# A change to a kernel

A Trainium2 kernel in raw Bass. Each change is traced through the code before it is run; then its result is given, and at the end why.

## The inputs

The reference program's inputs, by name, type and shape:

~~~text
L0_attn_x: float32 [4, 512, 256]
L0_attn_wq: float32 [256, 256]
L0_attn_bq: float32 [256]
L0_attn_wk: float32 [256, 256]
L0_attn_bk: float32 [256]
L0_attn_wv: float32 [256, 256]
L0_attn_bv: float32 [256]
L0_attn_wg: float32 [256, 256]
L0_attn_bg: float32 [256]
L0_attn_wo: float32 [256, 256]
L0_attn_bo: float32 [256]
L0_attn_gn_w: float32 [256]
L0_attn_gn_b: float32 [256]
L0_attn_gamma: float32 [16]
L0_ffn_gate_kernel: float32 [256, 8]
L0_ffn_w0_kernel: float32 [8, 256, 512]
L0_ffn_w1_kernel: float32 [8, 256, 512]
L0_ffn_wo_kernel: float32 [8, 512, 256]
L0_c: float32 [4, 256]
L0_wmod: float32 [256, 1536]
~~~

## The kernel

This version passes the check below. Parts that the changes do not touch are left out, as marked.

~~~python
from contextlib import ExitStack
# ... lines 2 to 7 stand in the diff
ACT = mybir.ActivationFunctionType
AX = mybir.AxisListType
P = 128
B, S, D = 4, 512, 256
H, DH = 16, 16
FT = D // P
HPT = H // FT
NC = S // P
NTOK = B * S
E, F = 8, 512
KF = F // P
TOPK = 2
EPS = 1e-5
COMB, TOK, BAT, ROW = D, D + E, D + E + 1, D + E + 2
META = ROW - D
REGION = NTOK + P
PAD_ROW = E * REGION
N_TILES = (NTOK * TOPK + E * (P - 1)) // P
EARLY = 10
assert EARLY <= ((B - 1) * S * TOPK - E * (P - 1)) // P
WE = FT * F * 2 + KF * D
# ... lines 29 to 41 left out
    def bank(self, name):
        return self.banks[self.names.index(name) % 2]
    def filled(self, b, name):
        return self.round(b, name) * len(self.names) + (self.names.index(name) + 1)
    def drains(self, b, name):
        return self.count(self.round(b, name), self.names.index(name))
    def count(self, r, i):
        w = self.who[i]
        return self.drained[w], r * self.who.count(w) + (CREDIT + self.who[:i + 1].count(w))
    def free(self, b, name):
        i, r = self.names.index(name), self.round(b, name)
        if i >= 2:
            return self.count(r, i - 2)
        w = self.who[i - 2]
        return self.drained[w], r * self.who.count(w) + (CREDIT - (1 - i))
def adaln_block(nc, x, wq, bq, wk, bk, wv, bv, wg, bg, wo, bo, gn_w, gn_b, gamma,
# ... lines 58 to 64 stand in the diff
        ctx.enter_context(nc.allow_non_contiguous_dma(reason="small vectors"))
        routed = nc.dram_tensor("routed", [PAD_ROW + P, ROW], F32, kind="Internal").ap()
        gb_dram = nc.dram_tensor("gb_dram", [B, D], F32, kind="Internal").ap()
        gsc_dram = nc.dram_tensor("gsc_dram", [B, 3 * D], F32, kind="Internal").ap()
        xs = sb("xs", [P, B * NC, D])
        wq_s, wk_s, wv_s, wg_s, wo_s = (sb(n, [P, FT, D]) for n in ("wq_s", "wk_s", "wv_s", "wg_s", "wo_s"))
        gate_s = sb("gate_s", [P, FT, E])
        we = sb("we", [P, E, WE])
        wmod_s = we[:, E - 1, :].rearrange("p (k n) -> p k n", k=FT)
        siluT = sb("siluT", [P, FT, B])
        bq_s, bk_s, bg_s, bgh_s, gnw_s, gnb_s, gcol = (
            sb(n, [P, FT]) for n in ("bq_s", "bk_s", "bg_s", "bgh_s", "gnw_s", "gnb_s", "gcol"))
        bv_bc, bo_bc = sb("bv_bc", [P, D]), sb("bo_bc", [P, D])
        gam_bc = sb("gam_bc", [P, H])
        ident, tri, ones, blk, blkavg = (sb(n, [P, P]) for n in ("ident", "tri", "ones", "blk", "blkavg"))
        hmask = sb("hmask", [P, HPT])
# ... lines 81 to 93 left out
        xn = sb("xn", [P, NC, D])
        hT = sb("hT", [P, FT, S])
        qT, kT, qd = sb("qT", [P, FT, S]), sb("kT", [P, FT, S]), sb("qd", [P, FT, S])
        qx = sb("qx", [P, FT, HPT * P])
        vx = sb("vx", [P, NC, 2 * D])
        kd = xn
# ... lines 100 to 102 left out
        stt = xn[:, NC - 1, :].rearrange("p (k n) -> p k n", k=FT)
# ... lines 104 to 111 left out
        spare = we[0:B, E - 2, :]
        modrow = spare[:, 0:4 * D]
        msgn, mmag = (spare[:, (4 + 2 * u) * D:(6 + 2 * u) * D].rearrange("b (m d) -> b m d", m=2) for u in range(2))
        zeros = h2[:, 0, 0:P]
        c_s, c_t = kT[0:B, 0, 0:D], kT[0:B, 1, 0:D]
        lg, mx, ix = sb("lg", [P, NC, E]), sb("mx", [P, NC, 8]), sb("ix", [P, NC, 8], U32)
        ixf, oh, msk, cmb = (sb("ixf", [P, NC, 2]), sb("oh", [P, 2, NC, E]), sb("msk", [P, NC, E]),
                             sb("cmb", [P, 2, NC, E]))
        vd, vt, pk = sb("vd", [P, NC]), sb("vt", [P, NC]), sb("pk", [P, 2, NC])
        carry = sb("carry", [P, NC + 1, E])
        pos, posk, posf = sb("pos", [P, NC, E]), sb("posk", [P, 2, NC, E]), sb("posf", [P, 2, NC])
        idx = sb("idx", [P, 2, NC], I32)
        cnt, cnti, tls, stc, enc, bas = (sb("cnt", [E, 1]), sb("cnti", [E, 1], I32), sb("tls", [E, 1]),
                                         sb("stc", [E, 1]), sb("enc", [E, 1]), sb("bas", [E, 1]))
        ecol_i, ecol, tile_i, tile_f = (sb("ecol_i", [E, 1], I32), sb("ecol", [E, 1]),
                                        sb("tile_i", [E, N_TILES], I32), sb("tile_f", [E, N_TILES]))
        ge, ine, row0 = (hT[0:E, 0, 64 * u:64 * u + N_TILES] for u in range(3))
        tab = hT[0:E, 1, 0:2 * N_TILES].rearrange("e (a n) -> e a n", a=2)
        tabi = [sb(f"tabi{u}", [1, 2, N_TILES], I32) for u in range(2)]
# ... lines 131 to 137 stand in the diff
        ey = [wg_s[:, u, :] for u in range(2)]
        gbr = [wv_s[:, u, :] for u in range(2)]
        meta = [sb(f"meta{u}", [P, META]) for u in range(4)]
        ps = [ctx.enter_context(nc.psum_tensor(f"ps{i}", [P, 512], F32)) for i in range(8)]
        ret = [ps[0], ps[1]]
        sc = [ps[2], ps[3]]
        up_ps = [[ps[2], ps[3]], [ps[0], ps[1]]]
        down_ps = ps[6][:, 0:D]
        table_ps = ps[7][:, D:2 * D]
        front = Ring(FRONT, [ps[4], ps[5]], sem("front_full"), {"act": sem("front_act"), "dve": sem("front_dve")})
        tail = Ring(TAIL, [ps[6], ps[7]], sem("tail_full"), {"act": sem("tail_act"), "dve": sem("tail_dve")},
                    LATER)
        def sems(names):
            return [sem(n) for n in names.split()]
        c_in, wmod_in, small_in, w_in, wo_in, we_in, gsc_in = sems("c_in wmod_in small_in w_in wo_in we_in gsc_in")
        x_in = sems("x_in0 x_in1 x_in2 x_in3")
        const_zero, const_ready, tmpl_ready, dve_const = sems("const_zero const_ready tmpl_ready dve_const")
        setup_chain, ln1_chain, front_chain, tail_chain, table_chain = sems(
            "setup_chain ln1_chain front_chain tail_chain table_chain")
        tanh_c, silu_ready, setup_pe, modT_ready, modrow_ready, bgh_ready, setup_done = sems(
            "tanh_c silu_ready setup_pe modT_ready modrow_ready bgh_ready setup_done")
        gb_out, gsc_out, tmpl_out = sems("gb_out gsc_out tmpl_out")
        var1, rstd1, shift1, xn_ready, qd_ready, qx_pool, qx_act, z_ready = sems(
            "var1 rstd1 shift1 xn_ready qd_ready qx_pool qx_act z_ready")
        scored, masked, pv_done, state_up = sems("scored masked pv_done state_up")
        gn_stat, gn_full, gn_dev, grstd, gn_ab, ro_ready, prod_ready = sems(
            "gn_stat gn_full gn_dev grstd gn_ab ro_ready prod_ready")
        x2_out, x2_last, var2, rstd2, h2n_ready, h2m_ready, h2_ready, row_ready = sems(
            "x2_out x2_last var2 rstd2 h2n_ready h2m_ready h2_ready row_ready")
        vd_ready, vt_ready, msk_ready, idx_ready, scattered, h2_free = sems(
            "vd_ready vt_ready msk_ready idx_ready scattered h2_free")
        pad_ready, pad_early, pad_out, tls_ready, table_pe, tab_ready = sems(
            "pad_ready pad_early pad_out tls_ready table_pe tab_ready")
# ... lines 171 to 177 stand in the diff
            if isinstance(i, int):
                return i // 2 + 1
            return loop_loads[0] + s // 2 + 1
        def gbr_value(i, s):
            return gbr_in[s % 2], 16 * row_loads(i, s)
        loop_loads = [None]
        def run_steps(eng, step, first=0):
# ... lines 185 to 198 stand in the diff
            base = [list(d) for d in ap.ap]
            return bass.AP(ap.tensor, ap.offset, [base[0], [4 * DH, pairs], [3 * DH, 2], [1, DH]])
        x_v = x.rearrange("b (t p) d -> b p t d", p=P)
        out_v = out[0:NTOK, :].rearrange("(b t p) d -> b p t d", p=P, t=NC)
        wk_v = lambda w: w.rearrange("(k p) n -> p k n", p=P)
        col = lambda v: v.rearrange("(k p) -> p k", p=P)
        wmod_v = wk_v(wmod)
        we_v = [(0, w0, FT, F), (FT * F, w1, FT, F), (2 * FT * F, wo_e, KF, D)]
        w0e = lambda e, k: we[:, e, k * F:(k + 1) * F]
        def tail_bank(b, name):
            return ps[7] if isinstance(b, int) and b == B - 1 and name in LATER else tail.bank(name)
        def wait(eng, pair):
            eng.wait_ge(pair[0], pair[1])
        def settle(eng, pairs, passed):
            for s, v in pairs:
                eng.wait_ge(s, v)
            eng.sem_inc(passed, 1)
        def tile_of_x(i):
            return xs[:, bass.ds(i, 1), :].rearrange("p a d -> p (a d)")
        def grp(b, n):
            return b * (4 * NC) + n
        block = ctx.enter_context(nc.Block())
        @block.sync
        def _(sp):
            def load_x(b):
                sp.dma_start(xs[:, b * NC:(b + 1) * NC, :], x_v[b]).then_inc(x_in[b], 16)
            def load_expert(e):
                for o, w, k, n in we_v:
                    sp.dma_start(we[:, e, o:o + k * n].rearrange("p (k n) -> p k n", k=k),
                                 w[e].rearrange("(k p) n -> p k n", p=P)).then_inc(we_in, 16)
# ... lines 229 to 251 left out
            def store_x(b, done_sem):
                wait(sp, tail.drains(b, "wo23"))
                sp.dma_start(out_v[bass.ds(b, 1)].rearrange("b p t d -> p (b t) d"),
                             xs[:, bass.ds(b * NC, NC), :]).then_inc(done_sem, 16)
            with sp.Fori(0, B - 1) as b:
                store_x(b, x2_out)
            def load_rows(i, s):
                r = sp.value_load(table(i)[0:1, 0, bass.ds(i, 1)], min_val=0, max_val=PAD_ROW)
                sp.wait_ge(row_used, i + 1)
                sp.dma_start(rows[s % 2], routed[bass.ds(r, P), :]).then_inc(row_in[s % 2], 16)
            sp.wait_ge(tab_ready, 2)
            sp.wait_ge(h2_free, B)
            for i in range(EARLY):
# ... lines 265 to 267 left out
                if i == 7:
                    sp.wait_ge(pad_ready, 1)
                    for e in range(E):
                        r = sp.value_load(padi[0:1, e:e + 1], min_val=0, max_val=PAD_ROW - P)
                        sp.dma_start(routed[bass.ds(r, P), :], tmpl[:, :]).then_inc(pad_out, 16)
            sp.wait_ge(tab_ready, 4)
# ... lines 274 to 276 left out
            loads = (N_TILES - EARLY) // 4
            with sp.Fori(0, loads) as j:
                for s in range(EARLY, EARLY + 4):
                    load_rows(4 * j + s, s)
            for i in range(EARLY + 4 * loads, N_TILES):
# ... lines 282 to 285 left out
            sp.wait_ge(added, 16 * N_TILES)
        @block.gpsimd
        def _(pool):
            g = nc.gpsimd
            for t, value in ((ident[:, :], 0.0), (tri[:, :], 1.0), (blk[:, :], 1.0), (hmask[:, :], 1.0),
                             (tmpl[:, :], 0.0)):
                last = g.memset(t, value)
            last.then_inc(const_zero, 1)
# ... lines 294 to 314 left out
            g.iota(tile_i[:, :], [[1, N_TILES]], base=0, channel_multiplier=0).then_inc(const_ready, 1)
            g.iota(tmpl[:, TOK:TOK + 1].bitcast(I32), [[0, 1]], base=NTOK, channel_multiplier=1).then_inc(tmpl_ready, 1)
            def power(out_, in_, n, done):
                g.tensor_tensor(out_, in_, mhalf[:, 0:n], ALU.pow).then_inc(done, 1)
            def expand_q(b, c):
                if c == 0:
                    wait(pool, front.drains(b, "q0"))
                pool.wait_ge(scored, grp(b, 4 + 4 * (c - 1) + 2))
                q = qT[:, 0, c * P:(c + 1) * P].unsqueeze(1).broadcast_to([P, HPT, P])
# ... lines 324 to 328 left out
            def modulate(b):
# ... lines 330 to 333 left out
                g.tensor_tensor(hv, hv, gsc[:, bass.ds(b, 1), 2 * D:3 * D].broadcast_to([P, NC, D]),
                                ALU.mult).then_inc(h2m_ready, 1)
                pool.wait_ge(h2m_ready, b + 1)
                g.tensor_tensor(hv, hv, gsc[:, bass.ds(b, 1), D:2 * D].broadcast_to([P, NC, D]),
                                ALU.add).then_inc(h2_ready, 1)
            def scatter(b, tiles):
                if 0 in tiles:
                    settle(pool, [(idx_ready, b + 1), (row_ready, b + 1)], pool_passed)
                for t in tiles:
                    for k in range(TOPK):
                        g.indirect_dma_start(routed, bass.IndirectOffsetOnAxis(ap=idx[:, k, t:t + 1], axis=0),
                                             h2[:, t, :], None).then_inc(scattered, 16)
# ... lines 346 to 354 left out
            pool.wait_ge(var1, 2)
            power(rs1[:, NC:B * NC], ve1[:, NC:B * NC], (B - 1) * NC, rstd1)
            for c in range(1, NC):
                expand_q(0, c)
            pool.wait_ge(gsc_in, 16)
            with pool.Fori(0, B - 1) as b:
                group_power(b)
                expand_q(b + 1, 0)
                modulate(b)
                expand_q(b + 1, 1)
                expand_q(b + 1, 2)
                expand_q(b + 1, 3)
                scatter(b, range(NC))
                scatter_done(b)
            def fetch_gb(i, s):
# ... lines 370 to 375 stand in the diff
                if not first:
                    pool.wait_ge(added, 16 * i)
                    pool.sem_inc(added_ok, 1)
                settle(pool, [(y_done, i + 3)], pool_passed)
# ... lines 380 to 399 stand in the diff
            for i in range(EARLY + 4 * loops, N_TILES):
                add_rows(i, i, last=i == N_TILES - 1)
        @block.scalar
        def _(act):
            a = nc.scalar
            act.wait_ge(c_in, 16)
            a.activation(c_t, c_s, ACT.Tanh, scale=0.5).then_inc(tanh_c, 1)
            for s, v in ((bq_s, bq), (bk_s, bk), (bg_s, bg), (gnw_s, gn_w), (gnb_s, gn_b)):
                act.dma_start(s[:, :], col(v)).then_inc(small_in, 16)
            act.dma_start(bv_bc[:, :], bv.partition_broadcast(P)).then_inc(small_in, 16)
            act.dma_start(bo_bc[:, :], bo.partition_broadcast(P)).then_inc(small_in, 16)
            act.dma_start(gam_bc[:, :], gamma.partition_broadcast(P)).then_inc(small_in, 16)
            for ft in range(FT):
                act.dma_start(gcol[:, ft:ft + 1], gamma[ft * HPT:(ft + 1) * HPT].unsqueeze(1).unsqueeze(2)
                              .broadcast_to([HPT, DH, 1])).then_inc(small_in, 16)
            def normed(b):
                for t in range(NC):
                    i = NC * b + t
                    a.activation(xn[:, t, :], tile_of_x(i), ACT.Identity, scale=rs1[:, bass.ds(i, 1)],
                                 bias=nmr1[:, bass.ds(i, 1)]).then_inc(xn_ready, 1)
            def features(b):
                for ft in range(FT):
                    act.wait_ge(front.full, front.filled(b, f"hT{ft}"))
                    a.activation(hT[:, ft, :], front.bank(f"hT{ft}")[:, :], ACT.Identity,
                                 scale=ca1T[:, ft, bass.ds(b, 1)], bias=saT[:, ft, bass.ds(b, 1)])\
                        .then_inc(front.drained["act"], 1)
            def bias(b, n, dst, vec, tiles=range(FT)):
                for ft in tiles:
                    act.wait_ge(front.full, front.filled(b, f"{n}{ft}"))
                    a.activation(dst[:, ft, :], front.bank(f"{n}{ft}")[:, :], ACT.Identity,
# ... lines 430 to 437 left out
            def expand_q(b, c):
                if c == 0:
                    wait(act, front.drains(b, "q1"))
                act.wait_ge(scored, grp(b, 4 + 4 * (c - 1) + 4))
                for h in range(HPT):
                    a.activation(qx[:, 1, h * P:(h + 1) * P], qT[:, 1, c * P:(c + 1) * P], ACT.Copy,
# ... lines 444 to 449 left out
            def h2_features(b):
                for ft in range(FT):
                    act.wait_ge(tail.full, tail.filled(b, f"h2T{ft}"))
                    a.copy(h2T[:, ft, :], tail_bank(b, f"h2T{ft}")[:, :]).then_inc(tail.drained["act"], 1)
# ... lines 454 to 465 left out
            bias(0, "q", qT, bq_s)
            bias(0, "k", kT, bk_s)
# ... lines 468 to 474 left out
            with act.Fori(0, B - 1) as b:
# ... lines 476 to 479 left out
                bias(b + 1, "q", qT, bq_s)
                bias(b + 1, "k", kT, bk_s, [0])
                group_normed(b)
                bias(b + 1, "k", kT, bk_s, [1])
                act.wait_ge(prod_ready, 2 * b + 2)
                gate(b + 1)
                expand_q(b + 1, 0)
                expand_q(b + 1, 1)
                h2_features(b)
                top_tanh(b)
                expand_q(b + 1, 2)
            b = B - 1
            expand_q(b, 3)
            act.sem_inc(it_act, 1)
            def turn_back(i, s):
                act.wait_ge(it_full, i + 3)
                act.wait_ge(dn_full, i + 1)
                a.copy(eit[s % 2], ps[5][:, :].rearrange("p (k n) -> p k n", k=KF)).then_inc(it_act, 1)
            def tanh_part(i, s):
# ... lines 499 to 509 stand in the diff
                if i == 2:
                    h2_features(b)
                if i == 3:
                    top_tanh(b)
            run_steps(act, act_step, first=4)
        @block.vector
        def _(dve):
            v = nc.vector
            class Chain:
                def __init__(self, s, per):
                    self.s, self.per, self.k = s, per, 0
                def start(self, b):
                    self.b, self.k = b, 0
                def inc(self, ins):
                    ins.then_inc(self.s, 1)
# ... lines 525 to 541 left out
            setup.inc(v.memset(vx[:, :, :], 0.0))
# ... lines 543 to 549 left out
            v.tensor_copy(siluT[:, :, :], ps[4][:, 0:FT * B].rearrange("p (k b) -> p k b", k=FT))\
                .then_inc(silu_ready, 1)
            def norm_stats(chain, first, n, tiles, st, mv, ve, ready, between=None):
                for t in range(n):
                    chain.inc(v.bn_stats(st[:, tiles + t, :], tile_of_x(first + t)))
                if between is not None:
                    between()
                if isinstance(first, int):
                    chain.wait()
                else:
                    settle(dve, [chain.value()], dve_passed)
# ... lines 561 to 573 left out
            modT = ps[5][:, 0:2 * FT * B].rearrange("p (k b) -> p k b", b=B)
# ... lines 575 to 579 left out
            setup.inc(v.tensor_copy(modrow[:, 0:512], ps[2][0:B, :]))
            setup.link(v.tensor_copy(modrow[:, 512:1024], ps[3][0:B, :]))
# ... lines 582 to 615 left out
            def decay_q(b):
                for ft in range(FT):
                    wait(dve, front.drains(b, f"q{ft}"))
                    v.tensor_tensor(qd[:, ft, :].rearrange("p (c n) -> p c n", c=NC),
                                    qT[:, ft, :].rearrange("p (c n) -> p c n", c=NC),
# ... lines 621 to 628 left out
            def rows_v(b, n, t0):
                dve.wait_ge(front.full, front.filled(b, n))
                for t in range(2):
                    ins = v.tensor_tensor(heads(vx[:, t0 + t, :], H // 2),
# ... lines 633 to 645 left out
            def chunk_dve(b, c, between={}):
                if c < NC - 1:
                    n = f"st{c}"
                    dve.wait_ge(tail.full, tail.filled(b, n))
                    if c == 2 and isinstance(b, int) and b == 0:
                        dve.sem_inc(tail.drained["dve"], 1)
                    dst = stt if c else state
                    v.tensor_tensor(dst[:, :, :], tail.bank(n)[:, 0:D].rearrange("p (k n) -> p k n", k=FT),
# ... lines 654 to 663 left out
                for g in range(4):
                    n = 4 * c + g
                    dve.wait_ge(scored, grp(b, n) + (4 + 1))
                    dve.wait_ge(pv_done, grp(b, n) + 1)
# ... lines 668 to 670 left out
                    for step in between.get(g, ()):
                        step()
            def group_norm(b, between=None):
                tl.start(b)
                settle(dve, [(pv_done, grp(b, 4 * NC) + 4)], dve_passed)
                for ft in range(FT):
                    tl.inc(v.bn_stats(gst[:, ft, :], ret[ft][:, :]))
                settle(dve, [tl.value()], dve_passed)
                tl.inc(v.bn_aggr(gmv[:, 0, :], gst[:, 0, :]))
                v.bn_aggr(gmv[:, 1, :], gst[:, 1, :]).then_inc(gn_stat, 1)
                dve.wait_ge(gn_full, b + 1)
                gb_ = tail.bank("gn")
                tl.link(v.tensor_copy(gav[:, :, :], gb_[:, 0:2 * FT].rearrange("p (k m) -> p k m", k=FT)))
                tl.link(v.tensor_tensor(gd[:, :], gmv[:, :, 0], gav[:, :, 0], ALU.subtract))
                v.tensor_tensor(gd2[:, :], gd[:, :], gd[:, :], ALU.mult).then_inc(gn_dev, 1)
                dve.wait_ge(tail.full, tail.filled(b, "gn"))
                v.scalar_tensor_tensor(out=gve[:, :], in0=gb_[:, 8:8 + FT], scalar=EPS, in1=gav[:, :, 1],
                                       op0=ALU.add, op1=ALU.add).then_inc(tail.drained["dve"], 1)
                if between is not None:
                    between()
                dve.wait_ge(grstd, b + 1)
                tl.link(v.scalar_tensor_tensor(out=gA[:, :], in0=grs[:, :], scalar=0.5, in1=gnw_s[:, :],
                                               op0=ALU.mult, op1=ALU.mult))
                tl.link(v.tensor_tensor(gt[:, :], gav[:, :, 0], gA[:, :], ALU.mult))
                v.tensor_tensor(gB[:, :], gnb_s[:, :], gt[:, :], ALU.subtract).then_inc(gn_ab, 1)
# ... lines 696 to 701 left out
            def attention_out(b):
                for n, t0 in (("wo01", 0), ("wo23", 2)):
# ... lines 704 to 706 left out
                    tl.link(v.tensor_tensor(att, att, gsc[:, bass.ds(b, 1), 0:D].broadcast_to([P, 2, D]), ALU.mult))
                    xv = xs[:, bass.ds(NC * b + t0, 2), :]
                    v.tensor_tensor(xv, xv, att, ALU.add).then_inc(tail.drained["dve"], 1)
            def second_stats(b, between=None):
                settle(dve, [tail.drains(b, "wo23")], dve_passed)
                norm_stats(tl, NC * b, NC, 0, st2, mv2, ve2, var2, between)
            def second_norm(b):
                dve.wait_ge(rstd2, b + 1)
                dve.wait_ge(h2_free, b + 1)
                for t in range(NC):
                    v.tensor_scalar(h2[:, t, 0:D], tile_of_x(NC * b + t), mv2[:, t, 0:1], rs2[:, t:t + 1],
                                    ALU.subtract, ALU.mult).then_inc(h2n_ready, 1)
# ... lines 719 to 722 left out
            def choose_top(b):
                settle(dve, [tail.drains(b, "logits")], dve_passed)
# ... lines 725 to 727 left out
                v.tensor_tensor(vd[:, :], mx[:, :, 0], mx[:, :, 1], ALU.subtract).then_inc(vd_ready, 1)
# ... lines 729 to 738 left out
            def choose_weights(b):
                tl.inc(v.tensor_copy(h2[:, :, TOK:TOK + 1].rearrange("p t a -> p (t a)").bitcast(I32),
                                     tokid[:, bass.ds(NC * b, NC)]))
                tl.inc(v.tensor_copy(h2[:, :, BAT:BAT + 1].rearrange("p t a -> p (t a)").bitcast(I32),
                                     batid[:, bass.ds(NC * b, NC)]))
# ... lines 744 to 771 left out
            def chunks_0_to_2(b, before=None):
                if before is None:
# ... lines 774 to 794 left out
            with dve.Fori(0, B - 1) as b:
                chunk_dve(b, 3)
                group_norm(b)
# ... lines 798 to 809 left out
            def tiles_of_experts(rnd):
# ... lines 811 to 813 left out
                else:
                    tb.link(v.memset(done[:, :], 0.0))
                    v.tensor_scalar(base0[:, :], ecol[:, :], float(REGION), float(-PAD_ROW), ALU.mult, ALU.add)\
                        .then_inc(pad_early, 1)
            def tiles_before(rnd):
# ... lines 819 to 822 left out
                v.tensor_tensor(tls[:, :], tlf[:, :], done[:, :], ALU.subtract).then_inc(tls_ready, 1)
            def tile_columns(rnd):
                dve.wait_ge(table_pe, 3 * rnd + 2)
                dve.wait_ge(tls_ready, 2 * rnd + 1)
                tb.link(v.tensor_scalar(stc[:, :], table_ps[0:E, 1:2], float(EARLY * rnd), None, ALU.add))
# ... lines 828 to 831 left out
                tb.link(v.scalar_tensor_tensor(out=bas[:, :], in0=done[:, :], scalar=float(P), in1=bas[:, :],
# ... lines 833 to 836 left out
                if not rnd:
                    tb.link(v.tensor_scalar(done[:, :], stc[:, :], -1.0, float(EARLY), ALU.mult, ALU.add))
                    tb.link(v.scalar_tensor_tensor(out=done[:, :], in0=done[:, :], scalar=0.0, in1=tls[:, :],
                                                   op0=ALU.max, op1=ALU.min))
                tb.link(v.tensor_tensor(tab[:, 0, :], row0, ine, ALU.mult))
                v.tensor_scalar(tab[:, 1, :], ine, ecol[:, 0:1], None, ALU.mult).then_inc(tls_ready, 1)
            def table_rows(rnd):
                dve.wait_ge(table_pe, 3 * rnd + 3)
                if rnd:
                    tb.link(v.tensor_copy(tabi[1][:, :, 0:EARLY], tabi[0][:, :, 0:EARLY]))
                lo, hi = (EARLY, N_TILES) if rnd else (0, EARLY)
                v.tensor_scalar(tabi[rnd][:, 0, lo:hi], table_ps[0:1, 128 + lo:128 + hi], float(PAD_ROW), None,
                                ALU.add).then_inc(tab_ready, 1)
                v.tensor_copy(tabi[rnd][:, 1, lo:hi], table_ps[0:1, 128 + N_TILES + lo:128 + N_TILES + hi])\
                    .then_inc(tab_ready, 1)
# ... lines 852 to 858 stand in the diff
                dve.wait_ge(th_done, i + 1)
                v.scalar_tensor_tensor(out=eth[s % 2], in0=eth[s % 2], scalar=1.0, in1=up_ps[s % 2][0][:, :],
                                       op0=ALU.add, op1=ALU.mult).then_inc(in_done, 1)
            def hidden(i, s):
                dve.wait_ge(up1_full, i + 1)
                dve.wait_ge(in_done, 2 * i + 5)
                dve.wait_ge(it_full, i + 1)
                v.tensor_tensor(ein[s % 2], eth[s % 2], up_ps[s % 2][1][:, :], ALU.mult).then_inc(in_done, 1)
            def weighted(i, s):
                e = dve.value_load(table(i)[0:1, 1, bass.ds(i, 1)], min_val=0, max_val=E - 1)
                dve.wait_ge(dn_full, i + 3)
                wait(dve, gbr_value(i, s))
                dve.wait_ge(added_ok, i + 3)
# ... lines 872 to 877 stand in the diff
                    hidden(i - 1, s - 1)
                if not (const and not 0 <= i - 2 < N_TILES):
                    weighted(i - 2, s - 2)
                if not (const and not 0 <= i + 1 < N_TILES):
# ... lines 882 to 887 stand in the diff
            dve.sem_inc(y_done, 2)
# ... lines 889 to 904 stand in the diff
                dve_step(i, i)
                if i == 3:
                    take_logits(b)
                    choose_top(b)
                    choose_places(b)
                    choose_weights(b)
                    dve.sem_inc(tail.drained["dve"], 1)
                elif i == 4:
                    places(b)
                    rows_of_tokens(b)
                    tiles_of_experts(1)
                elif i == 5:
                    tiles_before(1)
                elif i == 6:
                    tile_columns(1)
# ... lines 920 to 923 left out
        def _(pe):
            mm, tr = nc.tensor.matmul, nc.tensor.transpose
            pe.wait_ge(silu_ready, 1)
            pe.wait_ge(const_ready, CONSTS)
            for k in range(FT):
                last = tr(ps[4][:, k * B:(k + 1) * B], c_t[:, k * P:(k + 1) * P], ident[0:B, 0:B])
            last.then_inc(setup_pe, 1)
            pe.wait_ge(silu_ready, 2)
            pe.wait_ge(wmod_in, 16)
            for m in range(2 * FT):
                for k in range(FT):
                    last = mm(ps[5][:, m * B:(m + 1) * B], wmod_s[:, k, m * P:(m + 1) * P], siluT[:, k, :],
                              start=k == 0, stop=k == FT - 1)
            last.then_inc(setup_pe, 1)
            pe.sem_inc(scored, 4)
            pe.sem_inc(pv_done, 4)
            pe.wait_ge(modT_ready, 2)
            def turn_x(b):
                for ft in range(FT):
# ... lines 943 to 946 left out
                    for t in range(NC):
                        last = tr(front.bank(n)[:, t * P:(t + 1) * P], xn[:, t, ft * P:(ft + 1) * P], ident[:, :])
                    last.then_inc(front.full, 1)
            def project(b, w, s, tiles=range(FT), between=None):
                for ft in tiles:
                    n = f"{w}{ft}"
                    wait(pe, front.free(b, n))
                    for k in range(FT):
                        if k and between is not None:
                            between()
                        last = mm(front.bank(n)[:, :], s[:, k, ft * P:(ft + 1) * P], hT[:, k, :],
                                  start=k == 0, stop=k == FT - 1)
                    last.then_inc(front.full, 1)
            def rows_k(b):
                wait(pe, front.drains(b, "k1"))
                for n, c0, m in (("kd01", 0, 2), ("kd2", 2, 1)):
                    wait(pe, front.free(b, n))
                    for c in range(m):
                        for ft in range(FT):
                            last = tr(front.bank(n)[:, c * D + ft * P:c * D + (ft + 1) * P],
                                      kT[:, ft, (c0 + c) * P:(c0 + c + 1) * P], ident[:, :])
                    last.then_inc(front.full, 1)
            def rows_v(b, n, t0):
                wait(pe, front.free(b, n))
                for t in range(2):
                    for k in range(FT):
                        last = mm(front.bank(n)[:, t * D:(t + 1) * D], hT[:, k, (t0 + t) * P:(t0 + t + 1) * P],
                                  wv_s[:, k, :], start=k == 0, stop=k == FT - 1)
                last.then_inc(front.full, 1)
            def chunk_pe(b, c, between=None):
# ... lines 977 to 981 left out
                else:
                    if c == 1:
                        wait(pe, tail.drains(b, "st0"))
                        if isinstance(b, int) and b == 0:
# ... lines 986 to 988 left out
                    if c == 2:
                        wait(pe, front.drains(b, "v23"))
                        if isinstance(b, int) and b == 0:
                            pe.sem_inc(tail.full, 1)
                    for ft in range(FT):
                        mm(ret[ft][:, cs], state[:, ft, :], qd[:, ft, cs], start=True, stop=False,
                           skip_group_check=True)
                if c < NC - 1:
                    n = f"st{c}"
                    wait(pe, tail.free(b, n))
                    for ft in range(FT):
                        last = mm(tail.bank(n)[:, ft * P:(ft + 1) * P], kd[:, c, ft * P:(ft + 1) * P],
                                  heads(vx[:, c, ft * D:(ft + 1) * D], HPT // 2), start=True, stop=True)
                    last.then_inc(tail.full, 1)
                for g in range(4):
# ... lines 1004 to 1008 left out
                    pe.wait_ge(masked, grp(b, n) + 1)
                    mm(sc[n % 2][:, :], kT[:, ft, cs], qx[:, ft, (g % 2) * 512:(g % 2 + 1) * 512],
                       start=True, stop=True).then_inc(scored, 1)
                if between is not None:
                    between()
                for g in range(4):
                    n, ft = 4 * c + g, g // 2
                    pe.wait_ge(masked, grp(b, n) + (1 + 2))
                    for i in range(4):
                        j, q = (4 * (g % 2) + i) // 2, i % 2
                        at = ft * D + j * 4 * DH + q * 2 * DH
                        last = mm(ret[ft][32 * j:32 * j + 32, cs], vx[:, c, at:at + 2 * DH],
                                  sm[:, g, i * P:(i + 1) * P], start=c == 0 and q == 0, stop=q == 1,
                                  skip_group_check=True)
                    last.then_inc(pv_done, 1)
            def average(b):
                pe.wait_ge(gn_stat, b + 1)
                wait(pe, tail.free(b, "gn"))
                mm(tail.bank("gn")[:, 0:2 * FT], blkavg[:, :], gmv[:, :, :].rearrange("p k m -> p (k m)"),
                   start=True, stop=True).then_inc(gn_full, 1)
            def average_dev(b):
                pe.wait_ge(gn_dev, b + 1)
                mm(tail.bank("gn")[:, 8:8 + FT], blkavg[:, :], gd2[:, :], start=True, stop=True)\
                    .then_inc(tail.full, 1)
            def out_rows(b):
                pe.wait_ge(prod_ready, 2 * b + 2)
                for n, t0 in (("wo01", 0), ("wo23", 2)):
                    wait(pe, tail.free(b, n))
                    for t in range(2):
                        for k in range(FT):
                            last = mm(tail.bank(n)[:, t * D:(t + 1) * D], ro[:, k, (t0 + t) * P:(t0 + t + 1) * P],
                                      wo_s[:, k, :], start=k == 0, stop=k == FT - 1)
                    last.then_inc(tail.full, 1)
            def turn_h2(b):
                pe.wait_ge(h2_ready, b + 1)
                for ft in range(FT):
                    n = f"h2T{ft}"
                    wait(pe, tail.free(b, n))
                    if isinstance(b, int) and b == B - 1 and ft:
                        wait(pe, tail.drains(b, "h2T0"))
                    for t in range(NC):
                        last = tr(tail_bank(b, f"h2T{ft}")[:, t * P:(t + 1) * P], h2[:, t, ft * P:(ft + 1) * P], ident[:, :])
                    last.then_inc(tail.full, 1)
            def router(b):
                wait(pe, tail.free(b, "logits"))
                wait(pe, tail.drains(b, "h2T1"))
                for t in range(NC):
                    for k in range(FT):
                        last = mm(tail_bank(b, "logits")[:, t * E:(t + 1) * E], h2T[:, k, t * P:(t + 1) * P],
                                  gate_s[:, k, :], start=k == 0, stop=k == FT - 1)
                last.then_inc(tail.full, 1)
            def rank(b):
# ... lines 1061 to 1063 left out
                mm(tail_bank(b, "rank")[:, 0:NC * E], tri[:, :], mv, start=True, stop=True)
                mm(tail_bank(b, "rank")[:, 64:64 + NC * E], ones[:, :], mv, start=True, stop=True).then_inc(tail.full, 1)
            turn_x(0)
            for m in range(2):
                for k in range(FT):
                    last = mm(ps[2 + m][0:B, :], siluT[:, k, :], wmod_s[:, k, 512 * (m + 1):512 * (m + 2)],
                              start=k == 0, stop=k == FT - 1)
            last.then_inc(setup_pe, 1)
# ... lines 1072 to 1085 left out
            with pe.Fori(0, B - 1) as b:
                chunk_pe(b, 3, between=lambda: turn_x(b + 1))
# ... lines 1088 to 1090 left out
                project(b + 1, "q", wq_s, [1], between=lambda: average_dev(b))
# ... lines 1092 to 1100 left out
                chunk_pe(b + 1, 1, between=lambda: router(b))
                chunk_pe(b + 1, 2, between=lambda: rank(b))
            def counts(rnd):
                if rnd:
                    pe.wait_ge(pad_ready, 1)
                else:
                    pe.wait_ge(pad_early, 1)
                mm(table_ps[0:E, 0:1], carry[:, 0, :], ident[:, 0:1], start=True, stop=True).then_inc(table_pe, 1)
            def firsts(rnd):
                pe.wait_ge(tls_ready, 2 * rnd + 1)
                mm(table_ps[0:E, 1:2], tri[0:E, 0:E], tls[:, :], start=True, stop=True).then_inc(table_pe, 1)
            def fold(rnd):
                pe.wait_ge(tls_ready, 2 * rnd + 2)
                mm(table_ps[0:1, 128:128 + 2 * N_TILES], ones[0:E, 0:1], tab[:, :, :].rearrange("e a n -> e (a n)"),
                   start=True, stop=True).then_inc(table_pe, 1)
            def weights(e, o, n):
                return we[:, bass.ds(e, 1), o:o + n].rearrange("p a n -> p (a n)")
            def turn_rows(i, s):
                pe.wait_ge(row_in[s % 2], 16 * row_loads(i, s))
                if not (isinstance(i, int) and i < 1):
                    pe.wait_ge(rt_dve, i)
# ... lines 1122 to 1131 stand in the diff
                pe.wait_ge(it_act, i + 1)
                for k in range(KF):
                    last = tr(ps[5][:, k * P:(k + 1) * P], ein[s % 2][:, k * P:(k + 1) * P], ident[:, :])
                last.then_inc(it_full, 1)
            def down(i, s):
                e = pe.value_load(table(i)[0:1, 1, bass.ds(i, 1)], min_val=0, max_val=E - 1)
                pe.wait_ge(it_act, i + 2)
                pe.wait_ge(y_done, i + 2)
                for k in range(KF):
                    last = mm(down_ps, eit[s % 2][:, k, :], weights(e, 2 * FT * F + k * D, D),
                              start=k == 0, stop=k == KF - 1)
                last.then_inc(dn_full, 1)
            def pe_step(i, s, between=None, before_down=None):
                const = isinstance(i, int)
# ... lines 1146 to 1155 stand in the diff
                    turn_hidden(i - 1, s - 1)
# ... lines 1157 to 1163 stand in the diff
                    down(i - 1, s - 1)
            b = B - 1
            counts(0)
            chunk_pe(b, 3, between=lambda: firsts(0))
            fold(0)
            pe.wait_ge(tab_ready, 2)
            pe.wait_ge(we_in, 16 * 3 * E)
            pe.sem_inc(it_full, 2)
            pe.sem_inc(dn_full, 2)
            average(b)
            average_dev(b)
            turn_rows(0, 0)
            pe_step(0, 0)
            out_rows(b)
            def out_drained():
# ... lines 1179 to 1187 left out
            pe_step(3, 3, between=last_router)
# ... lines 1189 to 1192 left out
            pe_step(4, 4, between=last_rank)
            pe_step(5, 5, between=lambda: counts(1))
            pe_step(6, 6, between=lambda: firsts(1))
            pe_step(7, 7, between=lambda: fold(1))
# ... lines 1197 to 1200 left out
def kernel(**inputs):
# ... lines 1202 to 1207 left out
    for name in _INS:
        a = _np.ascontiguousarray(inputs[f"L0_{name}"])
        arrays[f"in_{name}_dram"] = a
        args.append(nc.dram_tensor(f"in_{name}_dram", a.shape, _mybir.dt.from_np(a.dtype), kind="ExternalInput").ap())
# ... lines 1212 to 1215 left out
~~~

## The check

Each version is built for the chip and then run in the instruction-level simulator with its race detector on. The run must end, and the outputs must be finite and agree with the reference within bounds. A version can fail by a data race, a semaphore race, a deadlock, NaN or inf, wrong values, a read of memory that it has not written, or a refusal by the build. The simulator fills memory that was never written with NaN and refuses most reads of bytes that still belong to an earlier tile.

## Change 1, to the kernel above

~~~diff
--- before.py
+++ after.py
@@ -2,6 +2,7 @@
 import concourse.bass as bass
 from concourse import mybir
 F32 = mybir.dt.float32
+F32R = mybir.dt.float32r
 I32 = mybir.dt.int32
 U32 = mybir.dt.uint32
 ALU = mybir.AluOpType
@@ -58,7 +59,9 @@
                 gate_k, w0, w1, wo_e, c, wmod, out):
     ctx = ExitStack()
     with ctx:
+        offset = {}
         def sb(name, shape, dt=F32):
+            offset[name] = nc.sbuf_base
             return ctx.enter_context(nc.sbuf_tensor(name, shape, dt))
         def sem(name):
             return ctx.enter_context(nc.semaphore(name))
@@ -131,7 +134,13 @@
         base0, tlf, done = sb("base0", [E, 1]), sb("tlf", [E, 1]), sb("done", [E, 1])
         padr, padi = sb("padr", [1, E]), sb("padi", [1, E], I32)
         rows = [w[:, :, :].rearrange("p k n -> p (k n)")[:, 0:ROW] for w in (wq_s, wk_s)]
-        rT = [xn[:, 2 * u, :].rearrange("p (k n) -> p k n", k=FT) for u in range(2)]
+        def half(name, shape, place, of):
+            return nc.alloc_sbuf_tensor_at(name, shape, F32R, offset=offset[place] + 4 * of)
+        rT_halves = half("rT_halves", [P, 2, 2, FT, P], "xn", 0)
+        rT_hi, rT_lo = ([rT_halves[:, u, v, :, :] for u in range(2)] for v in range(2))
+        w0_halves = half("w0_halves", [P, 2, FT * F], "vx", 0)
+        w1_hi, w1_lo = half("w1_hi", [P, FT * F], "qT", 0), half("w1_lo", [P, FT * F], "kT", 0)
+        w_hi, w_lo = [w0_halves[:, 0, :], w1_hi[:, :]], [w0_halves[:, 1, :], w1_lo[:, :]]
         eth = [sm[:, u, :] for u in range(2)]
         ein = [dmask[:, 4 * u:4 * u + 4, :].rearrange("p h n -> p (h n)") for u in range(2)]
         eit = [qx[:, u, 0:F].rearrange("p (k n) -> p k n", k=KF) for u in range(2)]
@@ -171,7 +180,8 @@
         row_in, gbr_in = sems("row_in0 row_in1"), sems("gbr_in0 gbr_in1")
         rt_full, rt_dve, row_used, up0_full, up1_full, th_done, in_done, it_full, it_act, dn_full, y_done = sems(
             "rt_full rt_dve row_used up0_full up1_full th_done in_done it_full it_act dn_full y_done")
-        added, added_ok, pool_passed, dve_passed = sems("added added_ok pool_passed dve_passed")
+        added, added_ok, pool_passed, dve_passed, act_passed = sems("added added_ok pool_passed dve_passed act_passed")
+        rt_hi, w_hi_ready, w_lo_ready = sem("rt_hi"), sems("w0_hi_ready w1_hi_ready"), sems("w0_lo_ready w1_lo_ready")
         SMALL, CONSTS = 16 * 10, 12
         N_FRONT_CHAIN, N_TAIL_CHAIN = 4, 45
         def row_loads(i, s):
@@ -185,14 +195,15 @@
             loops = (N_TILES - 1 - EARLY) // 4
             for i in range(first, EARLY):
                 step(i, i)
-            if eng is not nc.scalar:
-                eng.wait_ge(tab_ready, 4)
+            eng.wait_ge(tab_ready, 4)
             with eng.Fori(0, loops) as j:
                 loop_loads[0] = 2 * j
                 for s in range(EARLY, EARLY + 4):
                     step(4 * j + s, s)
             for i in range(EARLY + 4 * loops, N_TILES + 2):
                 step(i, i)
+        def expert_up(e, which):
+            return we[:, bass.ds(e, 1), which * FT * F:(which + 1) * FT * F].rearrange("p a n -> p (a n)")
         def table(i):
             return tabi[0] if isinstance(i, int) and i < EARLY else tabi[1]
         def heads(ap, pairs):
@@ -370,6 +381,11 @@
                 settle(pool, [(row_used, i + 3), (y_done, i + 1)], pool_passed)
                 g.indirect_dma_start(gbr[s % 2], None, gb_dram, bass.IndirectOffsetOnAxis(
                     ap=meta[s % 4][:, BAT - D:BAT - D + 1].bitcast(I32), axis=0)).then_inc(gbr_in[s % 2], 16)
+            def weights_lo(i, s):
+                e = pool.value_load(table(i)[0:1, 1, bass.ds(i, 1)], min_val=0, max_val=E - 1)
+                pool.wait_ge(w_hi_ready[1], i + 1)
+                g.tensor_tensor(w_lo[1], expert_up(e, 1), w_hi[1].bitcast(F32), ALU.subtract)\
+                    .then_inc(w_lo_ready[1], 1)
             def add_rows(i, s, first=False, last=False):
                 if not last:
                     fetch_gb(i + 1, s + 1)
@@ -380,20 +396,26 @@
                 g.indirect_dma_start(out, bass.IndirectOffsetOnAxis(
                     ap=meta[s % 4][:, TOK - D:TOK - D + 1].bitcast(I32), axis=0), ey[s % 2], None,
                     compute_op=ALU.add).then_inc(added, 16)
+                if not (isinstance(i, int) and i + 3 >= N_TILES):
+                    weights_lo(i + 3, s + 3)
             pool.sem_inc(added_ok, 4)
             pool.wait_ge(gb_out, 16)
             pool.wait_ge(x2_out, 16 * (B - 1))
             group_power(B - 1)
+            pool.wait_ge(tab_ready, 2)
+            weights_lo(0, 0)
             fetch_gb(0, 0)
+            weights_lo(1, 1)
             modulate(B - 1)
+            weights_lo(2, 2)
             for i in range(EARLY):
                 add_rows(i, i, first=i == 0)
-                if i == 2:
-                    scatter(B - 1, (0, 1))
-                if i == 3:
-                    scatter(B - 1, (2, 3))
+                if i == 4:
+                    pool.wait_ge(tab_ready, 4)
+                if 2 <= i < 2 + NC:
+                    scatter(B - 1, (i - 2,))
             pool.wait_ge(x2_last, 16)
-            loops = (N_TILES - 1 - EARLY) // 4
+            loops = (N_TILES - 3 - EARLY) // 4
             with pool.Fori(0, loops) as j:
                 for s in range(EARLY, EARLY + 4):
                     add_rows(4 * j + s, s)
@@ -499,11 +521,24 @@
                 act.wait_ge(up0_full, i + 1)
                 act.wait_ge(in_done, 2 * i + 2)
                 a.activation(eth[s % 2], up_ps[s % 2][0][:, :], ACT.Tanh, scale=0.5).then_inc(th_done, 1)
+            def weights_hi(i, s, which):
+                e = act.value_load(table(i)[0:1, 1, bass.ds(i, 1)], min_val=0, max_val=E - 1)
+                if not (isinstance(i, int) and i == 0):
+                    settle(act, [((up0_full, up1_full)[which], i)], act_passed)
+                a.copy(w_hi[which], expert_up(e, which)).then_inc(w_hi_ready[which], 1)
             def act_step(i, s):
                 if not (isinstance(i, int) and not 0 <= i - 1 < N_TILES):
                     turn_back(i - 1, s - 1)
                 if not (isinstance(i, int) and i >= N_TILES):
                     tanh_part(i, s)
+                if not (isinstance(i, int) and i + 1 >= N_TILES):
+                    for which in range(2):
+                        weights_hi(i + 1, s + 1, which)
+            act.wait_ge(tab_ready, 2)
+            act.wait_ge(we_in, 16 * 3 * E)
+            act.wait_ge(pv_done, grp(b, 4 * NC) + 4)
+            for which in range(2):
+                weights_hi(0, 0, which)
             group_normed(b)
             for i in range(4):
                 act_step(i, i)
@@ -852,7 +887,10 @@
                 dve.wait_ge(tab_ready, 2 * rnd + 2)
             def take_rows(i, s):
                 dve.wait_ge(rt_full, i + 1)
-                v.tensor_copy(rT[s % 2], ps[4][:, 0:D].rearrange("p (k n) -> p k n", k=FT)).then_inc(rt_dve, 1)
+                turned = ps[4][:, 0:D].rearrange("p (k n) -> p k n", k=FT)
+                v.tensor_copy(rT_hi[s % 2], turned).then_inc(rt_hi, 1)
+                dve.wait_ge(rt_hi, i + 1)
+                v.tensor_tensor(rT_lo[s % 2], turned, rT_hi[s % 2].bitcast(F32), ALU.subtract).then_inc(rt_dve, 1)
                 dve.wait_ge(added_ok, i + 1)
                 v.tensor_copy(meta[s % 4][:, :].bitcast(I32), rows[s % 2][:, D:ROW].bitcast(I32)).then_inc(row_used, 1)
             def silu_mul(i, s):
@@ -872,6 +910,11 @@
                 v.scalar_tensor_tensor(out=ey[s % 2], in0=down_ps,
                                        scalar=meta[s % 4][:, bass.ds(e, 1)], in1=gbr[s % 2],
                                        op0=ALU.mult, op1=ALU.mult).then_inc(y_done, 1)
+            def weights_lo(i, s):
+                e = dve.value_load(table(i)[0:1, 1, bass.ds(i, 1)], min_val=0, max_val=E - 1)
+                dve.wait_ge(w_hi_ready[0], i + 1)
+                v.tensor_tensor(w_lo[0], expert_up(e, 0), w_hi[0].bitcast(F32), ALU.subtract)\
+                    .then_inc(w_lo_ready[0], 1)
             def dve_step(i, s):
                 const = isinstance(i, int)
                 if not (const and not 0 <= i - 1 < N_TILES):
@@ -882,6 +925,8 @@
                     take_rows(i + 1, s + 1)
                 if not (const and not 0 <= i < N_TILES):
                     silu_mul(i, s)
+                if not (const and i + 1 >= N_TILES):
+                    weights_lo(i + 1, s + 1)
             b = B - 1
             dve.sem_inc(row_used, 2)
             dve.sem_inc(in_done, 4)
@@ -889,16 +934,18 @@
             tiles_of_experts(0)
             chunk_dve(b, 3, {0: [lambda: tiles_before(0)], 2: [lambda: tile_columns(0)]})
             table_rows(0)
-            group_norm(b, between=lambda: take_rows(0, 0))
+            group_norm(b, between=lambda: (weights_lo(0, 0), take_rows(0, 0)))
             take_rows(1, 1)
             gated(b)
             silu_mul(0, 0)
             hidden(0, 0)
+            weights_lo(1, 1)
             attention_out(b)
             wait(dve, tail.drains(b, "wo23"))
             dve.sem_inc(tail.drained["dve"], 2)
             silu_mul(1, 1)
             take_rows(2, 2)
+            weights_lo(2, 2)
             second_stats(b)
             second_norm(b)
             for i in range(2, 8):
@@ -1122,10 +1169,16 @@
                 for k in range(FT):
                     last = tr(ps[4][:, k * P:(k + 1) * P], rows[s % 2][:, k * P:(k + 1) * P], ident[:, :])
                 last.then_inc(rt_full, 1)
-            def up(i, s, e, which, done):
+            def up(i, s, which, done):
+                dst = up_ps[s % 2][which][:, :]
+                pe.wait_ge(w_hi_ready[which], i + 1)
                 for k in range(FT):
-                    last = mm(up_ps[s % 2][which][:, :], rT[s % 2][:, k, :],
-                              weights(e, (which * FT + k) * F, F), start=k == 0, stop=k == FT - 1)
+                    mm(dst, rT_hi[s % 2][:, k, :], w_hi[which][:, k * F:(k + 1) * F], start=k == 0, stop=False)
+                    mm(dst, rT_lo[s % 2][:, k, :], w_hi[which][:, k * F:(k + 1) * F], start=False, stop=False)
+                pe.wait_ge(w_lo_ready[which], i + 1)
+                for k in range(FT):
+                    last = mm(dst, rT_hi[s % 2][:, k, :], w_lo[which][:, k * F:(k + 1) * F],
+                              start=False, stop=k == FT - 1)
                 last.then_inc(done, 1)
             def turn_hidden(i, s):
                 pe.wait_ge(in_done, 2 * i + 6)
@@ -1146,10 +1199,9 @@
                 here = not (const and i >= N_TILES)
                 before = not (const and not 0 <= i - 1 < N_TILES)
                 if here:
-                    e = pe.value_load(table(i)[0:1, 1, bass.ds(i, 1)], min_val=0, max_val=E - 1)
                     pe.wait_ge(rt_dve, i + 1)
                     pe.wait_ge(in_done, 2 * i + 2)
-                    up(i, s, e, 0, up0_full)
+                    up(i, s, 0, up0_full)
                 if between is not None:
                     between()
                 if before:
@@ -1157,7 +1209,7 @@
                 if not (const and i + 1 >= N_TILES):
                     turn_rows(i + 1, s + 1)
                 if here:
-                    up(i, s, e, 1, up1_full)
+                    up(i, s, 1, up1_full)
                 if before_down is not None:
                     before_down()
                 if before:
~~~

### Trace

1. The hunks in diff order.
- The F32R name is added.
- `sb` records `offset[name]`.
- `rT` is replaced by `rT_halves` at the address of `xn`. `w0_halves` goes over `vx`, `w1_hi` over `qT` and `w1_lo` over `kT`.
- New semaphores are act_passed, rt_hi, w_hi_ready[2] and w_lo_ready[2].
- `run_steps` now makes ACT wait for tab_ready 4 too, and `expert_up` is added.
- Pool gets `weights_lo` for w1, called for i+3 in `add_rows`. It also gets waits for tab_ready 2 and 4, scatters one tile at a time, and a shorter loop count.
- ACT gets `weights_hi`, three waits before the first one, and calls for i+1.
- DVE `take_rows` writes hi, then lo. DVE `weights_lo` handles w0, with calls for 0, 1, 2 and then i+1.
- PE `up` becomes six matmuls, and its value_load goes.

2. Sizes. `rT_halves` has 2*2*2*128 = 1024 words, and `xn` has 4*256 = 1024. `w0_halves` has 2*1024 = 2048 words, and `vx` has 4*512 = 2048. `w1_hi` and `w1_lo` have 1024 words each, as `qT` and `kT` do. Nothing grows. Whether `nc.sbuf_base` read before the allocation equals the final address depends on the allocator's rounding and is not visible.

3. Is the old content dead? ACT waits `pv_done` for grp(3,16)+4 = 48+16+4 = 68. PE primes 4 and adds 64, so 68 is the last PV matmul. Earlier PE reads of `vx`, `qx`, `kT` and `kd` precede it. Pool and ACT reads of `qT` feed `qx`, whose scores precede PV. DVE writes `rT_halves` after `settle(dve, [(pv_done, ...+4)])` in `group_norm`. The last `stt` use is at c = 2 on DVE itself. Aliases in lines 100 to 111 are left out. In printed code these four buffers close.

4. Operand legality. `rT_hi`, `rT_lo`, `w_hi` and `w_lo` are all written as F32R by a copy or subtract, and both operands of each new matmul are F32R. Pool's subtract touches only SBUF, as the Trainium skill's PSUM page demands. DVE's subtract has one PSUM input and one SBUF input, inside that page's limit of one PSUM tensor input. The accumulation is one group per bank: start at k=0 of hi*hi, stop at the last hi*lo, with no other matmul on that bank between. Hi*hi + lo*hi + hi*lo keeps small error.

5. The hi/lo handshake. `weights_hi(i)` waits for up_full ≥ i, which is up(i-1) finished. That `up` waited for `w_lo_ready[which]` ≥ i, so the subtract that read the old `w_hi` is also done. `weights_lo(i)` waits for w_hi_ready ≥ i+1, which carries the release of the old `w_lo`. For i=5, ACT waits for 5 and PE waits for 6 and 6. The counters each have one incrementing engine. In `take_rows` the lo half waits for rt_hi ≥ i+1, so same-engine read-after-write on DVE is covered. The old `rT` slot is released through rt_full(i), which follows up(i-2) in PE order.

6. ACT at i=9 calls `weights_hi(10, 10)`, so `table(10)` is `tabi[1]`, before `eng.wait_ge(tab_ready, 4)`. Is it written? `tanh_part(9)` waits for up0_full 10. PE's up(9,0) waited for w_lo_ready[0] ≥ 10, which comes from DVE in dve_step(8). `table_rows(1)` ends in `dve.wait_ge(tab_ready, 2 * rnd + 2)`, so if it precedes dve_step(8) the read is ordered. DVE's own `weights_lo(10)` has the same cover.

7. Startup. Pool `weights_lo(2, 2)` needs w_hi_ready[1] = 3, from act_step(1), which needs up1_full 2. PE's up(1,1) needs w_lo_ready[1] = 2, and Pool gave that with `weights_lo(1, 1)`. DVE's `take_rows(1)` and `silu_mul(0, 0)` come before anything that wants `modulate(B - 1)`. Pool `fetch_gb(0)` needs row_used 3, which is 2 primed plus take_rows(0). No cycle appears in the printed lines.

8. Steady state. `add_rows(i)` calls weights_lo(i+3), which needs up(i+2,1). That needs hidden(i+1) in dve_step(i+2), after take_rows(i+2) with added_ok ≥ i+3. Pool has posted 4+i by then, so one remains in hand and this closes. `loops = (N_TILES - 3 - EARLY) // 4` keeps i+3 inside N_TILES within the loop. The constant tail guards with `i + 3 >= N_TILES`.

9. The new wait on Pool: `if i == 4: pool.wait_ge(tab_ready, 4)`, placed after add_rows(4). What has Pool posted? `pool.sem_inc(added_ok, 4)` plus one for each of i = 1, 2, 3, 4 gives added_ok = 8. The ninth comes from add_rows(5), behind this wait.

10. What gives tab_ready 4? `table_rows(1)` on DVE, after table_pe ≥ 6. The third round-1 count is `pe_step(7, 7, between=lambda: fold(1))`. Fold(1) needs tls_ready 4 from `tile_columns(1)`, after dve_step(6). PE's up(7,0) needs rt_dve 8, meaning take_rows(7), done in dve_step(6) with added_ok ≥ 8. So fold(1) runs.

11. Where is `table_rows(1)` on DVE? The loop is `for i in range(2, 8)`, with `dve_step(i, i)` first, then i==4 tiles_of_experts, i==5 tiles_before and i==6 tile_columns. The call is in lines 920 to 923, left out. On PE, counts, firsts and fold stand at steps 5, 6 and 7, matched by the consumers at DVE 5, 6 and, by that ladder, 7. The loop's bound of 8 has no other visible reason. This placement is inferred.

12. With that placement, dve_step(7) precedes table_rows(1). It contains hidden(6), then weighted(5), whose `added_ok` bound is 5+3 = 8 and is met. Its gbr came from fetch_gb(5) in add_rows(4). Then take_rows(8) does `dve.wait_ge(added_ok, i + 1)` = 9, and only 8 are posted. DVE waits for Pool's add_rows(5), and Pool waits for tab_ready 4 from DVE behind take_rows(8). The two wait on each other on every schedule.

13. Could step 12 fail? If table_rows(1) were issued under i==6, right after tile_columns(1), DVE would have needed only added_ok 8, and fold(1) could still run as in step 10. The wait would then just be met. That reading leaves i==7 empty, so it is the less likely one. Before the change Pool had no wait on tab_ready 4, so the passing kernel does not settle it.

14. Scatters. At i=2 Pool waits for idx_ready 4, produced after dve_step(3). Take_rows(4) there needs added_ok 5, and add_rows(2) has already given 6. Tiles 2 and 3 follow at i=4 and 5, still before x2_last, but they lie behind the wait of step 9.

15. Weighing. The handshake of the halves and the aliasing hold in the printed lines. Allocator rounding and the left-out aliases remain small risks. The strongest finding is the cycle between `added_ok` 9 in take_rows(8) and `tab_ready` 4 on Pool after add_rows(4). It is certain if table_rows(1) follows dve_step(7). The forecast is a hang.

Verdict before the run: it deadlocks (chance of passing: 27 in 100).

### Result

The version deadlocked.

~~~text
DeadlockException: Deadlock detected!
simulate(): machine quiescent with 11 timeline(s) still parked — deadlock:
  Core 0: PL waits for DVE, DVE waits for PL.
  The program has branches, so an instruction said to be still to come may never run.
  Core 0: PL is stuck at I-897 (RegisterMove, just before kernel.py:355): tab_ready (Sem174) is 2 and must be >= 4. DVE I-3494 (TensorScalarPtr, kernel.py:883) would add 1, but comes 8 instructions after I-3471, where DVE is stuck; 1 more instruction would add to it.
  Core 0: DVE is stuck at I-3471 (TensorCopy, kernel.py:895): added_ok (Sem191) is 8 and must be >= 9. PL I-909 (EventSemaphore, just before kernel.py:396) would add 1, but comes 7 instructions after I-897, where PL is stuck; 13 more instructions would add to it.
  Core 0: PE is stuck at I-5084 (Matmult, kernel.py:1180): w0_lo_ready (Sem198) is 8 and must be >= 9. DVE I-3484 (TensorTensor, kernel.py:916) would add 1, but comes 6 instructions after I-3471, where DVE is stuck; 6 more instructions would add to it.
  Core 0: SP is stuck at I-395 (EventSemaphore, just after kernel.py:272): tab_ready (Sem174) is 2 and must be >= 4. DVE I-3494 (TensorScalarPtr, kernel.py:883) would add 1, but comes 
~~~

## Trying a fix

Step 12 found this cycle: PL, at `tab_ready` 2 of 4, holds back `add_rows(5)`; DVE, at `added_ok` 8 of 9 in `take_rows(8)`, holds back `table_rows(1)`. Pool first reads `tabi[1]` in `add_rows(7)`, through `weights_lo(10)`, so its wait can follow `add_rows(6)`.

~~~diff
--- before.py
+++ after.py
@@ -411,5 +411,5 @@
             for i in range(EARLY):
                 add_rows(i, i, first=i == 0)
-                if i == 4:
+                if i == 6:
                     pool.wait_ge(tab_ready, 4)
                 if 2 <= i < 2 + NC:
~~~

`add_rows(5)` posts the ninth `added_ok` before its own `y_done` wait, so `take_rows(8)` and then `table_rows(1)` can run. `add_rows(6)` finishes only after `weighted(6)` in `dve_step(8)`, by when the table is written, and the wait still precedes `weights_lo(10)`. The risk is what the hang hid: a race over aliased buffers, ACT's read of `table(10)` ordered only through PE, or accuracy. A pass is likelier than not. Chance of passing: 77 in 100.

The patched version passed the check.

The run confirms that the wait after `add_rows(6)` ends the cycle, though the patched version was not run on a chip. The patch cures the fault and keeps the change whole; by the same count `i == 5` would serve too (not run). The forecast's "ordered only through PE" is false: `tanh_part(9)` also waits for `in_done` 20, which DVE's `hidden(7)` completes after `table_rows(1)`.

## Why change 1 failed

The rule comes from the code: two engines deadlock when each waits for an increment that stands behind the other's wait. Before the change Pool did not read the table and had no wait on it in the printed lines, so its ninth `added_ok` did not depend on the second half. The Trainium skill's page on debugging hangs lists an unsatisfiable set of semaphore waits as a cause, so a chip would hang too (not run).

The trace in hindsight. The forecast was right, and steps 9 and 12 decided it. Steps 11 to 13 rested on left-out lines: where `table_rows(1)` stands on DVE was inferred from the ladder of callbacks. The message settles it, since the `tab_ready` increment comes 8 instructions after the stuck copy, so the alternative of step 13 is out. Step 14 also rests on left-out lines: `last_rank` in `pe_step(4, 4)` and `places(b)` under `i == 4` suggest that `idx_ready` 4 comes after `dve_step(4)`, not `dve_step(3)`; `take_rows(5)` there needs `added_ok` 6, which `add_rows(2)` has given, so the forecast does not change. Steps 2 and 3 left allocator rounding and unseen aliases open; the failing run stopped before settling them, but the patched version keeps that layout and passed the check. The trace named no second fault, and the passing run showed none.

To carry over. When a wait is added to an engine that also returns credits, count the credits posted before the wait against those the producer needs before its increment, and keep the first read of the awaited data ordered after its write.
